# A change to a kernel

A Trainium2 kernel in raw Bass for eight cores. Each change is traced through the code before it is run; then its result is given, and at the end why.

## The inputs

From the reference program:

~~~python
kernel_name = 'mk_seq_preln_d1_jaxref_1024_330d30'
def setup_inputs(seed: int = 0):
    np.random.seed(seed)
    _w = jnp.asarray
    def _L0_attn_setup():
        import jax, jax.numpy as jnp
        import numpy as np
        KEY_DIM = 64
        key = jax.random.key(seed)
        ks = jax.random.split(key, 5)
        B, N, D, H, K, V = (2, 2048, 1024, 16, 64, 64)
        scale = 0.02
        return {'x': jax.random.normal(ks[0], (B, N, D), dtype=jnp.float32), 'query_proj': jax.random.normal(ks[1], (H, K, D), dtype=jnp.float32) * scale, 'key_proj': jax.random.normal(ks[2], (D, K), dtype=jnp.float32) * scale, 'value_proj': jax.random.normal(ks[3], (D, V), dtype=jnp.float32) * scale, 'output_proj': jax.random.normal(ks[4], (D, H, V), dtype=jnp.float32) * scale}
    _L0_attn_in = _L0_attn_setup()
    def _L0_ffn_setup():
        import jax, jax.numpy as jnp
        import numpy as np
        D_MODEL = 1024
        M = 64
        INNER = 16
        key = jax.random.key(seed)
        ks = jax.random.split(key, 9)
        def init(k, shape, fan_in):
            bound = 1.0 / np.sqrt(fan_in)
            return jax.random.uniform(k, shape, jnp.float32, -bound, bound)
        x = jax.random.normal(ks[0], (16, 4096, D_MODEL), dtype=jnp.float32)
        Win = init(ks[1], (D_MODEL, M), D_MODEL)
        bin_ = init(ks[2], (M,), D_MODEL)
        W1 = init(ks[3], (M, INNER), 1)
        b1 = init(ks[4], (M, INNER), 1)
        W2 = init(ks[5], (M, INNER), INNER)
        b2 = init(ks[6], (M,), INNER)
        Wout = init(ks[7], (M, D_MODEL), M)
        bout = init(ks[8], (D_MODEL,), M)
        return {'x': x, 'Win': Win, 'bin_': bin_, 'W1': W1, 'b1': b1, 'W2': W2, 'b2': b2, 'Wout': Wout, 'bout': bout}
    _L0_ffn_in = _L0_ffn_setup()
    _d = {
        "L0_attn_x": _L0_attn_in["x"],
        "L0_attn_query_proj": _L0_attn_in["query_proj"],
        "L0_attn_key_proj": _L0_attn_in["key_proj"],
        "L0_attn_value_proj": _L0_attn_in["value_proj"],
        "L0_attn_output_proj": _L0_attn_in["output_proj"],
        "L0_ffn_Win": _L0_ffn_in["Win"],
        "L0_ffn_bin_": _L0_ffn_in["bin_"],
        "L0_ffn_W1": _L0_ffn_in["W1"],
        "L0_ffn_b1": _L0_ffn_in["b1"],
        "L0_ffn_W2": _L0_ffn_in["W2"],
        "L0_ffn_b2": _L0_ffn_in["b2"],
        "L0_ffn_Wout": _L0_ffn_in["Wout"],
        "L0_ffn_bout": _L0_ffn_in["bout"],
    }
    _x0 = _d["L0_attn_x"]
    _d["L0_attn_x"] = jax.random.normal(jax.random.fold_in(jax.random.key(seed), 1), (4, 4096, 1024), dtype=_x0.dtype)
    del _x0
    return _d
~~~

## The kernel

This version passes the check below. Lines that stand in the diff are not repeated here, as marked.

~~~python
import contextlib
import numpy as np
import ml_dtypes
import concourse.bass as bass
import concourse.mybir as mybir
from concourse.bass_utils import run_bass_kernel_spmd
from concourse.alu_op_type import AluOpType as ALU
F32 = mybir.dt.float32
BF16 = mybir.dt.bfloat16
AF = mybir.ActivationFunctionType
D = 1024
DCH = 8
NOWN = 2048
NFULL = 4096
NHP = 8
NK = 4
NTW = 512
NTILES = 32
NSLAB = 8
# ... lines 20 to 28 stand in the diff
    SEG_AT.append(SEG_AT[-1] + _b - _a)
NG = SEG_AT[-1]
# ... lines 31 to 63 stand in the diff
    def wait_ge(self, *a, **k):
        return self
    then_inc = matmul = transpose = tensor_copy = tensor_scalar = tensor_tensor = wait_ge
    scalar_tensor_tensor = bn_stats = bn_aggr = wait_ge
def pace(pe_side, dve_side):
    at = {}
    now = [-2]
    def note(name, value):
        at[name, value] = now[0]
    def ok(need, lag):
        return all(v <= 0 or at.get((name, v), 1 << 30) <= now[0] - lag for name, v in need)
    pe, dve = pe_side(Dry(), note), dve_side(Dry(), note)
    head = {"pe": next(pe), "dve": next(dve)}
    counts = {"pe0": {}, "pe1": {}, "dve0": {}, "dve1": {}}
# ... lines 78 to 83 stand in the diff
        if g + 2 < NG:
            k, hp, a, b = SEGS[SEG_OF[g + 2]]
            mc = a + g + 2 - SEG_AT[SEG_OF[g + 2]]
# ... lines 87 to 116 stand in the diff
    x_own = nc.dram_tensor("x_own", [NOWN, D], F32, kind="ExternalInput").ap()
    x_oth = nc.dram_tensor("x_oth", [NOWN, D], F32, kind="ExternalInput").ap()
    wq_d = nc.dram_tensor("wq", [NHP, 128, DCH * 128], F32, kind="ExternalInput").ap()
    wk_d = nc.dram_tensor("wk", [128, DCH * 128], F32, kind="ExternalInput").ap()
    wv_d = nc.dram_tensor("wv", [128, DCH * 64], F32, kind="ExternalInput").ap()
    wp_d = nc.dram_tensor("wp", [128, DCH * D], F32, kind="ExternalInput").ap()
    win_d = nc.dram_tensor("win2", [128, DCH * 128], F32, kind="ExternalInput").ap()
    wout_d = nc.dram_tensor("wout2", [128, D], F32, kind="ExternalInput").ap()
    w1p_d = nc.dram_tensor("w1p", [128, 8], F32, kind="ExternalInput").ap()
    b1p_d = nc.dram_tensor("b1p", [128, 8], F32, kind="ExternalInput").ap()
    w2p_d = nc.dram_tensor("w2p", [128, 8], F32, kind="ExternalInput").ap()
    bin2_d = nc.dram_tensor("bin2", [128, 1], F32, kind="ExternalInput").ap()
    b2h_d = nc.dram_tensor("b2h", [128, 1], F32, kind="ExternalInput").ap()
# ... lines 130 to 136 stand in the diff
    def xtile(i):
        return xo_r[i] if i < OTILES else xt_r[i - OTILES]
    st = contextlib.ExitStack()
    with st:
        def sbuf(name, shape, dt):
            return st.enter_context(nc.sbuf_tensor(name, shape, dt))
        def psum(name, shape):
            return st.enter_context(nc.psum_tensor(name, shape, F32))
        def sem(name):
            return st.enter_context(nc.semaphore("sem_" + name))
        wqb = sbuf("wqb", [128, NHP, DCH, 128], BF16)
        wpb = sbuf("wpb", [128, DCH, D], BF16)
        wkb = sbuf("wkb", [128, DCH, 128], BF16)
        wvb = sbuf("wvb", [128, DCH, 64], BF16)
        winb = sbuf("winb", [128, DCH, 128], BF16)
        woutb = sbuf("woutb", [128, D], BF16)
        identb = sbuf("identb", [128, 128], BF16)
        boutbc = sbuf("boutbc_s", [128, D], F32)
        w1p = sbuf("w1p_s", [128, 8], F32)
        b1p = sbuf("b1p_s", [128, 8], F32)
        b1adj = sbuf("b1adj", [128, 8], F32)
        w2p = sbuf("w2p_s", [128, 8], F32)
        bin2 = sbuf("bin2_s", [128, 1], F32)
        b2h = sbuf("b2h_s", [128, 1], F32)
        mhalf = sbuf("mhalf", [128, 1], F32)
        lnst = sbuf("lnst", [128, 4, 12], F32)
        lnmv = sbuf("lnmv", [128, 4, 2], F32)
# ... lines 164 to 199 stand in the diff
        b1s = sem("b1adj_set")
        bns = sem("bn_stats")
        agg = sem("ln_aggr")
        nrm = sem("normed")
# ... lines 204 to 222 stand in the diff
                free = ("sev", n - 1)
                if kind in ("tr", "rt"):
                    li = a if kind == "tr" else NTILES + a
# ... lines 226 to 233 stand in the diff
                        if j == 4:
                            yield []
                        r = te.transpose(view[:, j * 128:(j + 1) * 128],
                                         r1u[:, li % 2, j * 128:(j + 1) * 128], identb[:])
                elif kind == "K":
# ... lines 239 to 245 stand in the diff
                        r = te.matmul(bank[:], wkb[:, j, :], r1t[:, slab_buf(a), j, :],
                                      start=(j == 0), stop=(j == DCH - 1))
                elif kind == "V":
# ... lines 249 to 255 stand in the diff
                        for j in range(DCH):
                            r = te.matmul(bank[:, sl * 64:(sl + 1) * 64],
                                          r1t[:, slab_buf(a), j, sl * 128:(sl + 1) * 128],
                                          wvb[:, j, :], start=(j == 0), stop=(j == DCH - 1))
                elif kind == "Q":
# ... lines 261 to 279 stand in the diff
                        r = te.matmul(bank[:], ot[:, blk % 2, c, t * 128:(t + 1) * 128],
                                      wpb[:, c, b * 512:(b + 1) * 512],
                                      start=(c == 0), stop=(c == DCH - 1))
                elif kind == "s2":
# ... lines 284 to 290 stand in the diff
                        r = te.matmul(bank[:], winb[:, j, :], r2t[:, j, :],
                                      start=(j == 0), stop=(j == DCH - 1))
                else:
                    blk, t = a // 4, a % 4
# ... lines 295 to 327 stand in the diff
            v.wait_ge(xl[q], tile_val(li))
            v.bn_stats(lnst[:, q, 0:6], xbuf[:, q, 0:512])
            v.bn_stats(lnst[:, q, 6:12], xbuf[:, q, 512:1024]).then_inc(bns, 1)
            v.wait_ge(bns, li + 1)
            v.bn_aggr(lnmv[:, q, :], lnst[:, q, :]).then_inc(agg, 1)
        def ln_norm(v, li):
            q = li % 4
            v.wait_ge(rsd, li + 1)
            v.tensor_scalar(r1u[:, li % 2, :], xbuf[:, q, :], lnmv[:, q, 0:1], rstd[:, q, :],
                            op0=ALU.subtract, op1=ALU.mult).then_inc(nrm, 1)
        def dve_side(v, note):
            stats = norms = 0
            late = []
            for n, (kind, a, b) in enumerate(USES):
                if kind not in ("op", "rt", "s2", "fo"):
                    ahead = [u[1] for u in USES[n:n + 3] if u[0] == "tr"]
                    while ahead and stats <= ahead[-1]:
                        yield []
                        ln_stats(v, stats)
                        stats += 1
                        note("agg", stats)
                    ahead = [u[1] for u in USES[n:n + 2] if u[0] == "tr"]
                    while ahead and norms <= ahead[-1]:
                        yield [("agg", norms + 1)]
# ... lines 352 to 357 stand in the diff
                if kind == "tr":
                    v.tensor_copy(r1t[:, slab_buf(a // 4), :, (a % 4) * 128:(a % 4 + 1) * 128],
                                  bank[:, :].bitcast(BF16).rearrange("p (j t) -> p j t", t=128)
                                  ).then_inc(sev, 1)
# ... lines 362 to 371 stand in the diff
                        v.wait_ge(xl[t], tile_val(NTILES + a))
                    xh = xbuf[:, t, b * 512:(b + 1) * 512]
                    v.tensor_tensor(xh, xh, bank[:], op=ALU.add).then_inc(sev, 1)
                elif kind == "rt":
                    t = a % 4
                    v.tensor_copy(r2t[:, :, t * 128:(t + 1) * 128],
                                  bank[:, :].bitcast(BF16).rearrange("p (j t) -> p j t", t=128)
                                  ).then_inc(sev, 1)
                elif kind == "s2":
                    v.tensor_copy(s2sb, bank[:]).then_inc(sev, 1)
                else:
                    t = a % 4
                    v.wait_ge(bad, a + 1)
                    xh = xbuf[:, t, b * 512:(b + 1) * 512]
                    v.tensor_tensor(xh, xh, bank[:], op=ALU.add).then_inc(sev, 1)
                note("sev", n + 1)
                if late and kind != "rt":
                    li = late.pop()
                    yield [("agg", li + 1)]
                    ln_norm(v, li)
                    note("nrm", li + 1)
# ... lines 393 to 399 stand in the diff
                if kind == "rt" and late:
                    li = late.pop()
                    yield [("agg", li + 1)]
                    ln_norm(v, li)
# ... lines 404 to 419 stand in the diff
                        elif 1 < p < 7:
                            v.wait_ge(gac, 6 * a + p - 1)
                            v.tensor_tensor(gacc[p % 2], gacc[(p + 1) % 2], hh, op=ALU.add).then_inc(gac, 1)
                        elif p == 7:
                            v.wait_ge(gac, 6 * a + 6)
                            v.tensor_tensor(g2b[:], gacc[0], hh, op=ALU.add).then_inc(g2c, 1)
                    note("g2c", a + 1)
        counts = pace(pe_side, dve_side)
        def run(gen, n):
            for _ in range(n):
                next(gen, None)
        block = st.enter_context(nc.Block())
        @block.tensor
        def _(te):
# ... lines 434 to 449 stand in the diff
                    for hh in range(2):
                        mm = te.matmul(sps[g % 2][:, hh * 512:(hh + 1) * 512],
# ... lines 452 to 513 stand in the diff
        def rstd_of(e, li):
            q = li % 4
            e.wait_ge(agg, li + 1)
            e.tensor_scalar(lnve[:, q, :], lnmv[:, q, 1:2], EPS, None, op0=ALU.add).then_inc(veps, 1)
            e.wait_ge(veps, li + 1)
            e.tensor_tensor(rstd[:, q, :], lnve[:, q, :], mhalf[:], op=ALU.pow).then_inc(rsd, 1)
        def add_bout(e, t):
            e.wait_ge(nrm, NTILES + t + 1)
            e.tensor_tensor(xbuf[:, t % 4, :], xbuf[:, t % 4, :], boutbc[:], op=ALU.add).then_inc(bad, 1)
        @block.gpsimd
        def _(e):
# ... lines 525 to 533 stand in the diff
                if 1 <= i < NHP:
                    e.dma_start(wqb[:, i], wq_d[i].rearrange("p (j m) -> p j m", m=128)).then_inc(wql[i], 16)
                if i == 20:
# ... lines 537 to 543 stand in the diff
                    if t % 4:
# ... lines 545 to 596 stand in the diff
    if "nc" not in _NC_CACHE:
        _NC_CACHE["nc"] = build_nc()
    return _NC_CACHE["nc"]
def host_prep(inputs):
    f = np.float32
    x = np.asarray(inputs["L0_attn_x"], f)
    Wq = np.asarray(inputs["L0_attn_query_proj"], f)
    Wk = np.asarray(inputs["L0_attn_key_proj"], f)
    Wv = np.asarray(inputs["L0_attn_value_proj"], f)
    Wp = np.asarray(inputs["L0_attn_output_proj"], f)
    Win = np.asarray(inputs["L0_ffn_Win"], f)
    bin_ = np.asarray(inputs["L0_ffn_bin_"], f)
    W1 = np.asarray(inputs["L0_ffn_W1"], f)
    b1 = np.asarray(inputs["L0_ffn_b1"], f)
    W2 = np.asarray(inputs["L0_ffn_W2"], f)
    b2 = np.asarray(inputs["L0_ffn_b2"], f)
    Wout = np.asarray(inputs["L0_ffn_Wout"], f)
    bout = np.asarray(inputs["L0_ffn_bout"], f)
    def chunks(w):
        return np.ascontiguousarray(w.reshape(DCH, 128, -1).transpose(1, 0, 2).reshape(128, -1))
    wq = Wq.transpose(2, 0, 1).reshape(DCH, 128, NHP, 128)
    common = {
        "wq": np.ascontiguousarray(wq.transpose(2, 1, 0, 3).reshape(NHP, 128, D)),
        "wk": chunks(np.concatenate([Wk, Wk], axis=1)),
        "wv": chunks(Wv),
        "wp": chunks(Wp.transpose(1, 2, 0).reshape(D, D)),
        "win2": chunks(np.concatenate([Win, Win], axis=1)),
        "wout2": np.ascontiguousarray(np.concatenate([Wout, Wout], axis=0)),
        "w1p": np.ascontiguousarray(np.concatenate([W1[:, 0::2], W1[:, 1::2]], axis=0)),
        "b1p": np.ascontiguousarray(np.concatenate([b1[:, 0::2], b1[:, 1::2]], axis=0)),
        "w2p": np.ascontiguousarray(np.concatenate([W2[:, 0::2], W2[:, 1::2]], axis=0)),
        "bin2": np.ascontiguousarray(np.concatenate([bin_, bin_])[:, None]),
        "b2h": np.ascontiguousarray(np.concatenate([b2, np.zeros(64, f)])[:, None]),
        "boutbc": np.ascontiguousarray(np.broadcast_to(bout, (128, D))),
        "ident": np.eye(128, dtype=ml_dtypes.bfloat16),
    }
    in_maps = []
    for c in range(8):
        b, h = c // 2, c % 2
        m = dict(common)
        m["x_own"] = np.ascontiguousarray(x[b, h * NOWN:(h + 1) * NOWN])
        m["x_oth"] = np.ascontiguousarray(x[b, (1 - h) * NOWN:(2 - h) * NOWN])
        in_maps.append(m)
    return in_maps
def kernel(**inputs):
    in_maps = host_prep(inputs)
    nc = _get_nc()
    res = run_bass_kernel_spmd(nc, in_maps, core_ids=list(range(8)))
    out = np.empty((4, 4096, 1024), np.float32)
    for c in range(8):
        b, h = c // 2, c % 2
        out[b, h * NOWN:(h + 1) * NOWN] = np.asarray(res.results[c]["out"])
    return out
~~~

## The check

Each version is built for the chip and then run in the instruction-level simulator with its race detector on. The run must end, and the outputs must be finite and agree with the reference within bounds. A version can fail by a data race, a semaphore race, a deadlock, NaN or inf, wrong values, a read of memory that it has not written, or a refusal by the build. The simulator fills memory that was never written with NaN and refuses most reads of bytes that still belong to an earlier tile.

## Change 1, to the kernel above

~~~diff
--- before.py
+++ after.py
@@ -20,9 +20,9 @@
 OTILES = 16
 EPS = 1e-5
 NPT = 8
-Z_RECIP = 6
-Z_NORM = 14
-SEGS = [(0, hp, 8 * part, 8 * part + 8) for part in range(4) for hp in range(NHP)]
+SEGS = [(0, 0, 0, 4), (0, 1, 0, 4), (0, 0, 4, 8), (0, 1, 4, 8)]
+SEGS += [(0, hp, 0, 8) for hp in range(2, NHP)]
+SEGS += [(0, hp, 4 * sl, 4 * sl + 4) for sl in range(2, NSLAB) for hp in range(NHP)]
 SEGS += [(k, hp, 0, 32) for k in range(1, NK) for hp in range(NHP)]
 SEG_AT = [0]
 for _k, _hp, _a, _b in SEGS:
@@ -31,33 +31,45 @@
 SEG_OF = [s for s in range(len(SEGS)) for _ in range(SEG_AT[s + 1] - SEG_AT[s])]
 def last_part(s):
     return SEGS[s][3] == 32
-def halves_at(s, r):
-    early = {3: [0], 4: [1, 2], 5: [3], 6: [4], 7: [5, 6]}
-    if r in early:
-        return early[r]
-    return [r - 1] if 8 <= r <= SEG_AT[s + 1] - SEG_AT[s] else []
+def pv_at(s, r):
+    d = 1 if SEGS[s][0] == 0 else 2
+    if r < d:
+        return []
+    if r < 3 * d:
+        return list(range(3 * (r - d), 3 * (r - d) + 3))
+    return [2 * r, 2 * r + 1]
 def phase_a_order():
     def slab(s):
         return [("tr", i, 0) for i in range(4 * s, 4 * s + 4)] + [("K", s, 0)]
     def q(k, *chunks):
         return [("Q", k, c) for c in chunks]
-    o = slab(0) + q(0, 0) + [("V", 0, 0)] + q(0, 1, 2) + slab(1) + [("V", 1, 0)]
-    o += q(0, 3, 4) + slab(2) + [("V", 2, 0)] + q(0, 5, 6) + slab(3) + [("V", 3, 0)] + q(0, 7)
-    for s in range(4, NSLAB):
-        o += slab(s) + q(1, 2 * (s - 4)) + [("V", s, 0)] + q(1, 2 * (s - 4) + 1)
-    return o
-def output_order(b, qk):
-    q = [("Q", qk, c) for c in range(NHP)] if qk < NK else [()] * NHP
+    o = slab(0) + q(0, 0) + [("V", 0, 0)] + q(0, 1) + slab(1) + [("V", 1, 0)]
+    o += q(0, 2, 3, 4, 5, 6, 7)
+    for s in range(2, NSLAB):
+        o += slab(s) + [("V", s, 0)]
+    return o + q(1, 0) + [("ot", 0, hp) for hp in range(NHP - 1)]
+def output_order(b):
+    k = b + 1
     op = [[("op", 4 * b + t, h) for h in range(2)] for t in range(4)]
     rt = [("rt", 4 * b + t, 0) for t in range(4)]
     fo = [("fo", 4 * b + t, h) for t in range(4) for h in range(2)]
-    o = q[0:2] + op[0] + [q[2]] + op[1] + [q[3], rt[0]] + op[2] + [q[4], rt[1]] + op[3]
-    o += [q[5], rt[2], q[6], rt[3], ("s2", b, 0), q[7]] + fo
-    return [u for u in o if u]
+    part = [op[0], op[1], rt[0:1] + op[2], rt[1:2] + op[3], rt[2:4], [("s2", b, 0)], fo[0:4], fo[4:8]]
+    o = []
+    for j in range(NHP):
+        if k < NK:
+            o += [("Q", k, j + 1)] if j < NHP - 1 else [("Q", k + 1, 0)] if k + 1 < NK else []
+        if j or k == NK:
+            o += [("ot", k, j - 1)] if k < NK else [("ot", b, NHP - 1)] if j == 0 else []
+        else:
+            o += [("ot", b, NHP - 1)]
+        o += part[j]
+    return o
 USES = phase_a_order()
 for _b in range(NK):
-    USES += output_order(_b, _b + 2)
+    USES += output_order(_b)
 USE_NO = {u: n for n, u in enumerate(USES)}
+ACT_USES = [n for n, u in enumerate(USES) if u[0] == "tr" and u[1] < 4]
+N_ACT = len(ACT_USES)
 def slab_buf(s):
     return s if s < 4 else 4 if s % 2 == 0 else 0
 class Dry:
@@ -78,6 +90,7 @@
     def run(which, gen, where):
         counts[where][now[0]] = counts[where].get(now[0], 0) + 1
         head[which] = next(gen, None)
+    credit = 0
     for g in range(-2, NG + 1):
         now[0] = g
         want = []
@@ -87,30 +100,27 @@
             want.append(("sev", USE_NO["Q", k, hp] + 1))
             want.append(("sev", USE_NO["K", mc // 4, 0] + 1))
         if 0 <= g < NG:
-            k, hp, a, b = SEGS[SEG_OF[g]]
-            want.append(("sev", USE_NO["V", (a + g - SEG_AT[SEG_OF[g]]) // 4, 0] + 1))
+            s = SEG_OF[g]
+            for h in pv_at(s, g - SEG_AT[s]):
+                want.append(("sev", USE_NO["V", (SEGS[s][2] + h // 2) // 4, 0] + 1))
         for s in range(len(SEGS)):
-            if last_part(s) and g == SEG_AT[s + 1] + Z_NORM:
-                note("otm", 8 * SEGS[s][0] + SEGS[s][1] + 1)
+            if last_part(s) and g == SEG_AT[s + 1]:
+                note("onr", 8 * SEGS[s][0] + SEGS[s][1] + 1)
         while not ok(want, 0):
             if head["pe"] is not None and ok(head["pe"], 0):
                 run("pe", pe, "pe0")
             else:
-                assert ok(head["dve"], 0), (g, head)
+                assert head["dve"] is not None and ok(head["dve"], 0), (g, head)
                 run("dve", dve, "dve0")
         if g < 0 or g >= NG:
             continue
         s = SEG_OF[g]
-        r = g - SEG_AT[s]
-        n = 3 - len(halves_at(s, r)) * 2 if r > 0 else 1
-        if s >= 32 and r % 3 == 0:
-            n = min(n, 0)
-        for _ in range(n):
+        halves = len(pv_at(s, g - SEG_AT[s]))
+        for _ in range({0: 2, 2: 1, 3: 0}[halves]):
             if head["pe"] is not None and ok(head["pe"], 1):
                 run("pe", pe, "pe1")
-        for _ in range(0 if r < 2 else 1):
-            if head["dve"] is not None and ok(head["dve"], 1):
-                run("dve", dve, "dve1")
+        if g + 1 != SEG_AT[s + 1] and head["dve"] is not None and ok(head["dve"], 1):
+            run("dve", dve, "dve1")
     return counts
 def build_nc():
     nc = bass.Bass("TRN2", target_bir_lowering=False)
@@ -130,7 +140,6 @@
     bout_d = nc.dram_tensor("boutbc", [128, D], F32, kind="ExternalInput").ap()
     ident_d = nc.dram_tensor("ident", [128, 128], BF16, kind="ExternalInput").ap()
     out_d = nc.dram_tensor("out", [NOWN, D], F32, kind="ExternalOutput").ap()
-    rz_d = nc.dram_tensor("rz", [NK * NHP, 2 * NTW], F32, kind="Internal").ap()
     xo_r = x_own.rearrange("(t p) d -> t p d", p=128)
     xt_r = x_oth.rearrange("(t p) d -> t p d", p=128)
     out_r = out_d.rearrange("(t p) d -> t p d", p=128)
@@ -164,36 +173,36 @@
         lnve = sbuf("lnve", [128, 4, 1], F32)
         rstd = sbuf("rstd", [128, 4, 1], F32)
         k2t = sbuf("k2t", [128, NFULL], BF16)
-        vab = sbuf("vab", [128, 32, 129], BF16)
+        vab = sbuf("vab", [128, 32, 65], BF16)
         r1t = sbuf("r1t", [128, 5, DCH, NTW], BF16)
         qt = sbuf("qt", [128, 2, NHP, NTW], BF16)
         ot = sbuf("ot", [128, 2, NHP, NTW], BF16)
         ptu = sbuf("ptu", [128, NPT, 1024], BF16)
         xbuf = sbuf("xbuf", [128, 4, D], F32)
         r1u = sbuf("r1u", [128, 2, D], BF16)
-        oun = sbuf("oun", [128, 8, 2, NTW], F32)
-        zrow = sbuf("zrow", [128, 2, 8], F32)
-        zrec = sbuf("zrec", [128, 2, 8], F32)
-        rcpb = sbuf("rcpb", [128, 2, NTW], F32)
+        oacc = sbuf("oacc", [128, NHP, 2, 260], F32)
+        zrec = sbuf("zrec", [128, 2, 2, 4, 1], F32)
+        on = sbuf("on", [128, 2, 4, 128], BF16)
         g2b = sbuf("g2b", [128, NTW], BF16)
+        s2sb = sbuf("s2sb", [128, NTW], F32)[:, :]
+        hz = [sbuf(f"hz{q}", [128, NTW], F32)[:, :] for q in range(2)]
+        hr = [sbuf(f"hr{q}", [128, NTW], F32)[:, :] for q in range(2)]
+        gacc = [sbuf(f"gacc{q}", [128, NTW], F32)[:, :] for q in range(2)]
+        warm = sbuf("warm", [128, 1], F32)
         r2t = r1t[:, 4]
-        s2sb = oun[:, 2, 0, :]
-        hz = [oun[:, 2, 1, :], oun[:, 3, 0, :]]
-        hr = [oun[:, 3, 1, :], oun[:, 4, 0, :]]
-        gacc = [oun[:, 4, 1, :], oun[:, 5, 0, :]]
         sps = [psum("spa", [128, 1024]), psum("spb", [128, 1024])]
-        obk = [psum("oA", [128, NTW]), psum("oB", [128, NTW])]
+        obk = psum("ob", [128, 1024])
         side = [psum("sda", [128, NTW]), psum("sdb", [128, NTW])]
+        osum = obk[:, :].rearrange("p (h x) -> p h x", h=2)[:, :, 0:260]
         idl = sem("ident_load")
         small = sem("small_loads")
         xl = [sem(f"xload{q}") for q in range(4)]
         wkl, wvl, wpl, winl, woutl = (sem(n + "_load") for n in ("wk", "wv", "wp", "win", "wout"))
         wql = [sem(f"wq_load{c}") for c in range(NHP)]
-        zgat = [sem(f"z_gathered{q}") for q in range(2)]
-        zwr = [sem(f"recip_written{q}") for q in range(2)]
-        zbc = [sem(f"recip_broadcast{q}") for q in range(2)]
+        boutl = sem("bout_load")
         ost = [sem(f"ostore{q}") for q in range(4)]
         pset = sem("pool_set")
+        wset = sem("warm_set")
         veps = sem("var_eps")
         rsd = sem("rstd_set")
         bad = sem("bout_added")
@@ -204,19 +213,24 @@
         sev = sem("side_evac")
         oev = sem("o_evac")
         rcp = sem("z_recip")
-        otm = sem("o_normed")
+        onr = sem("o_normed")
         ffn = sem("ffn_op")
         gac = sem("g_accum")
         g2c = sem("g2_cast")
         ex = sem("exped")
         smm = sem("s_mm")
         smd = sem("side_mm")
-        pvh = sem("pv_first_half")
+        sea = sem("side_evac_act")
         pvd = sem("pv_mm")
         def tile_val(li):
             return 16 * (li // 4 + 1)
-        def z_val(n):
-            return n // 2 + 1
+        def wait_ev(e, n):
+            if n in ACT_USES:
+                e.wait_ge(sea, ACT_USES.index(n) + 1)
+            elif n >= 0:
+                e.wait_ge(sev, ev_val(n))
+        def ev_val(n):
+            return n + 1 - sum(1 for u in ACT_USES if u <= n)
         def pe_side(te, note):
             for n, (kind, a, b) in enumerate(USES):
                 bank = side[n % 2]
@@ -226,8 +240,7 @@
                     yield [free, ("nrm", li + 1)]
                     if n == 0:
                         te.wait_ge(idl, 16)
-                    if n >= 2:
-                        te.wait_ge(sev, n - 1)
+                    wait_ev(te, n - 2)
                     te.wait_ge(nrm, li + 1)
                     view = bank[:, :].bitcast(BF16)
                     for j in range(DCH):
@@ -239,7 +252,7 @@
                     yield [("sev", n)]
                     if a == 0:
                         te.wait_ge(wkl, 16)
-                    te.wait_ge(sev, n)
+                    wait_ev(te, n - 1)
                     for j in range(DCH):
                         if j:
                             yield []
@@ -249,7 +262,7 @@
                     yield [free]
                     if a == 0:
                         te.wait_ge(wvl, 16)
-                    te.wait_ge(sev, n - 1)
+                    wait_ev(te, n - 2)
                     for sl in range(4):
                         if sl:
                             yield []
@@ -261,19 +274,27 @@
                     yield [free]
                     if a == 0:
                         te.wait_ge(wql[b], 16)
-                    te.wait_ge(sev, n - 1)
+                    wait_ev(te, n - 2)
                     for j in range(DCH):
                         if j:
                             yield []
                         r = te.matmul(bank[:], wqb[:, b, j, :], r1t[:, a, j, :],
                                       start=(j == 0), stop=(j == DCH - 1))
+                elif kind == "ot":
+                    yield [free, ("onr", 8 * a + b + 1)]
+                    wait_ev(te, n - 2)
+                    te.wait_ge(onr, 8 * a + b + 1)
+                    view = bank[:, :].bitcast(BF16)
+                    for c in range(4):
+                        r = te.transpose(view[:, c * 128:(c + 1) * 128], on[:, b % 2, c, :], identb[:])
                 elif kind == "op":
                     blk, t = a // 4, a % 4
-                    yield [free, ("otm", 8 * (blk + 1))]
+                    done = USE_NO["ot", blk, NHP - 1]
+                    yield [free, ("sev", done + 1)]
                     if a == 0 and b == 0:
                         te.wait_ge(wpl, 16)
-                    te.wait_ge(sev, n - 1)
-                    te.wait_ge(otm, 8 * (blk + 1))
+                    wait_ev(te, n - 2)
+                    wait_ev(te, done)
                     for c in range(DCH):
                         if c:
                             yield []
@@ -284,7 +305,7 @@
                     yield [("sev", n)]
                     if a == 0:
                         te.wait_ge(winl, 16)
-                    te.wait_ge(sev, n)
+                    wait_ev(te, n - 1)
                     for j in range(DCH):
                         if j:
                             yield []
@@ -295,33 +316,25 @@
                     yield [free, ("g2c", blk + 1)]
                     if a == 0 and b == 0:
                         te.wait_ge(woutl, 16)
-                    te.wait_ge(sev, n - 1)
+                    wait_ev(te, n - 2)
                     te.wait_ge(g2c, blk + 1)
                     r = te.matmul(bank[:], g2b[:, t * 128:(t + 1) * 128],
                                   woutb[:, b * 512:(b + 1) * 512], start=True, stop=True)
                 r.then_inc(smd, 1)
                 note("smd", n + 1)
+                if n in ACT_USES:
+                    note("sev", n + 1)
         def pv_half(te, s, h):
             k, hp, a, b = SEGS[s]
-            p = h // 2
-            swap = (h + p) % 2
             n = SEG_AT[s + 1] - SEG_AT[s]
-            if h % 2:
-                te.wait_ge(pvh, SEG_AT[s] // 2 + p + 1)
-            for g in (SEG_AT[s] + 2 * p, SEG_AT[s] + 2 * p + 1):
-                mc = a + g - SEG_AT[s]
-                for rg in range(2):
-                    hd = rg ^ swap
-                    rows = slice(64 * rg, 64 * rg + 64)
-                    lhs = vab[rows, mc, 64:129] if hd == 0 else vab[rows, mc, 0:128]
-                    o = obk[0][0:65, :] if hd == 0 else obk[1][:]
-                    r = te.matmul(o, lhs, ptu[rows, g % NPT, hd * 512:(hd + 1) * 512],
-                                  start=(h == 0 and g == SEG_AT[s]),
-                                  stop=(h == n - 1 and g == SEG_AT[s] + n - 1),
-                                  skip_group_check=True)
-            if h % 2 == 0:
-                r.then_inc(pvh, 1)
-            elif h == n - 1:
+            i, hd = h // 2, h % 2
+            g = SEG_AT[s] + i
+            for c in range(4):
+                r = te.matmul(osum[:, hd, c * 65:(c + 1) * 65],
+                              ptu[:, g % NPT, hd * 512 + c * 128:hd * 512 + (c + 1) * 128],
+                              vab[:, a + i, :], start=(i == 0 and c == 0), stop=(i == n - 1),
+                              skip_group_check=True)
+            if h == 2 * n - 1:
                 r.then_inc(pvd, 1)
         def ln_stats(v, li):
             q = li % 4
@@ -352,6 +365,8 @@
                         ln_norm(v, norms)
                         norms += 1
                         note("nrm", norms)
+                if n in ACT_USES:
+                    continue
                 bank = side[n % 2]
                 yield [("smd", n + 1)]
                 v.wait_ge(smd, n + 1)
@@ -362,10 +377,12 @@
                 elif kind == "K":
                     v.tensor_copy(k2t[:, a * 512:(a + 1) * 512], bank[:]).then_inc(sev, 1)
                 elif kind == "V":
-                    v.tensor_copy(vab[:, 4 * a:4 * a + 4, 64:128],
+                    v.tensor_copy(vab[:, 4 * a:4 * a + 4, 0:64],
                                   bank[:, 0:256].rearrange("p (m d) -> p m d", d=64)).then_inc(sev, 1)
                 elif kind == "Q":
                     v.tensor_copy(qt[:, a % 2, b, :], bank[:]).then_inc(sev, 1)
+                elif kind == "ot":
+                    v.tensor_copy(ot[:, a % 2, b, :], bank[:, :].bitcast(BF16)[:, 0:512]).then_inc(sev, 1)
                 elif kind == "op":
                     t = a % 4
                     if b == 0:
@@ -393,7 +410,7 @@
                 if kind == "op" and b == 1:
                     li = NTILES + a
                     yield []
-                    v.wait_ge(sev, n + 1)
+                    v.wait_ge(sev, ev_val(n))
                     ln_stats(v, li)
                     note("agg", li + 1)
                     late.append(li)
@@ -404,16 +421,19 @@
                     note("nrm", li + 1)
                 if kind == "s2":
                     f = 16 * a
-                    v.wait_ge(sev, n + 1)
+                    v.wait_ge(sev, ev_val(n))
                     for p in range(8):
                         yield []
                         z, hh = hz[p % 2], hr[p % 2]
                         v.tensor_scalar(z, s2sb, w1p[:, p:p + 1], b1adj[:, p:p + 1],
                                         op0=ALU.mult, op1=ALU.add).then_inc(ffn, 1)
+                        yield []
                         v.wait_ge(ffn, f + 2 * p + 1)
                         v.tensor_scalar(hh, z, 0.0, w2p[:, p:p + 1], op0=ALU.max,
                                         op1=ALU.mult).then_inc(ffn, 1)
-                        v.wait_ge(ffn, f + 2 * p + 2)
+                        if p:
+                            yield []
+                            v.wait_ge(ffn, f + 2 * p + 2)
                         if p == 1:
                             v.scalar_tensor_tensor(gacc[1], hr[0], b2h[:], hh, op0=ALU.add,
                                                    op1=ALU.add).then_inc(gac, 1)
@@ -434,16 +454,16 @@
             gen = pe_side(te, lambda *a: None)
             next(gen)
             te.wait_ge(pset, 1)
-            for g in range(-2, NG + 1):
+            for g in range(-2, NG):
                 run(gen, counts["pe0"].get(g, 0))
                 if g + 2 < NG:
                     s = SEG_OF[g + 2]
                     k, hp, a, b = SEGS[s]
                     r = g + 2 - SEG_AT[s]
                     if r == 0:
-                        te.wait_ge(sev, USE_NO["Q", k, hp] + 1)
+                        wait_ev(te, USE_NO["Q", k, hp])
                     if k == 0 and hp == 0 and (a + r) % 4 == 0:
-                        te.wait_ge(sev, USE_NO["K", (a + r) // 4, 0] + 1)
+                        wait_ev(te, USE_NO["K", (a + r) // 4, 0])
                     if g >= 0:
                         te.wait_ge(ex, g + 1)
                     mc = a + r
@@ -452,62 +472,66 @@
                                        k2t[hh * 64:hh * 64 + 64, mc * 128:(mc + 1) * 128],
                                        qt[hh * 64:hh * 64 + 64, k % 2, hp, :], start=True, stop=True)
                     mm.then_inc(smm, 1)
-                elif g >= 0:
-                    te.wait_ge(ex, min(g + 1, NG))
-                for s in sorted({SEG_OF[max(g - 1, 0)], SEG_OF[min(max(g, 0), NG - 1)]}):
-                    for h in halves_at(s, g - SEG_AT[s]):
-                        k, hp, a, b = SEGS[s]
+                else:
+                    te.wait_ge(ex, g + 1)
+                if g >= 0:
+                    s = SEG_OF[g]
+                    k, hp, a, b = SEGS[s]
+                    for h in pv_at(s, g - SEG_AT[s]):
                         if h == 0 and s > 0:
-                            te.wait_ge(oev, s)
-                        if k == 0 and hp == 0 and h % 4 == 0:
-                            te.wait_ge(sev, USE_NO["V", (a + h) // 4, 0] + 1)
+                            before = SEGS[s - 1]
+                            if before[0] == 0:
+                                te.wait_ge(oev, s)
+                            else:
+                                te.wait_ge(onr, 8 * before[0] + before[1] + 1)
+                        if k == 0 and hp == 0 and h % 8 == 0:
+                            wait_ev(te, USE_NO["V", (a + h // 2) // 4, 0])
                         pv_half(te, s, h)
                 run(gen, counts["pe1"].get(g, 0))
             run(gen, 1 << 20)
         def o_out(v, s):
             k, hp, a, b = SEGS[s]
-            q = hp if k == 0 else hp % 2
             v.wait_ge(pvd, s + 1)
-            if a == 0:
-                v.tensor_copy(oun[0:65, q, 0, :], obk[0][0:65, :])
-                v.tensor_copy(oun[:, q, 1, :], obk[1][:]).then_inc(oev, 1)
-            else:
-                v.tensor_tensor(oun[0:65, q, 0, :], oun[0:65, q, 0, :], obk[0][0:65, :], op=ALU.add)
-                v.tensor_tensor(oun[:, q, 1, :], oun[:, q, 1, :], obk[1][:], op=ALU.add).then_inc(oev, 1)
-        def z_recip(v, s):
-            k, hp, a, b = SEGS[s]
-            n = 8 * k + hp
-            v.wait_ge(zgat[n % 2], 32 * z_val(n))
-            v.reciprocal(zrec[:, n % 2, :], zrow[:, n % 2, :]).then_inc(rcp, 1)
-        def o_norm(v, s):
-            k, hp, a, b = SEGS[s]
-            n = 8 * k + hp
-            q = hp if k == 0 else hp % 2
-            v.wait_ge(zbc[n % 2], 32 * z_val(n))
-            v.tensor_tensor(ot[0:64, k % 2, hp, :], oun[0:64, q, 0, :], rcpb[0:64, n % 2, :], op=ALU.mult)
-            v.tensor_tensor(ot[64:128, k % 2, hp, :], oun[64:128, q, 1, :], rcpb[64:128, n % 2, :],
-                            op=ALU.mult).then_inc(otm, 1)
+            if k == 0:
+                if a == 0:
+                    v.tensor_copy(oacc[:, hp], osum).then_inc(oev, 1)
+                else:
+                    v.tensor_tensor(oacc[:, hp], oacc[:, hp], osum, op=ALU.add).then_inc(oev, 1)
+            if last_part(s):
+                n = 8 * k + hp
+                src = oacc[:, hp] if k == 0 else osum
+                src = src.rearrange("p h (c e) -> p h c e", e=65)
+                if k == 0:
+                    v.wait_ge(oev, s + 1)
+                v.reciprocal(zrec[:, n % 2], src[:, :, :, 64:65]).then_inc(rcp, 1)
+                v.wait_ge(rcp, n + 1)
+                r = v.tensor_tensor(on[:, n % 2].rearrange("p c (h e) -> p h c e", h=2),
+                                    src[:, :, :, 0:64], zrec[:, n % 2].to_broadcast([128, 2, 4, 64]),
+                                    op=ALU.mult)
+                r.then_inc(onr, 1)
         @block.vector
         def _(v):
-            v.wait_ge(small, 16 * 6)
-            v.scalar_tensor_tensor(b1adj[:], w1p[:], bin2[:], b1p[:], op0=ALU.mult, op1=ALU.add)
             gen = dve_side(v, lambda *a: None)
             next(gen)
             for g in range(-2, NG + 1):
                 run(gen, counts["dve0"].get(g, 0))
-                for s in range(len(SEGS)):
-                    if g == SEG_AT[s + 1]:
-                        o_out(v, s)
-                    if last_part(s) and g == SEG_AT[s + 1] + Z_RECIP:
-                        z_recip(v, s)
-                    if last_part(s) and g == SEG_AT[s + 1] + Z_NORM:
-                        o_norm(v, s)
+                if g > 0 and g in SEG_AT:
+                    o_out(v, SEG_AT.index(g) - 1)
+                if g == 0:
+                    v.wait_ge(small, 16 * 5)
+                    v.scalar_tensor_tensor(b1adj[:], w1p[:], bin2[:], b1p[:], op0=ALU.mult, op1=ALU.add)
                 run(gen, counts["dve1"].get(g, 0))
-            z_recip(v, len(SEGS) - 1)
-            o_norm(v, len(SEGS) - 1)
             run(gen, 1 << 20)
         @block.scalar
         def _(sc):
+            sc.wait_ge(wset, 1)
+            sc.activation(warm[:], warm[:], AF.Exp)
+            for n in ACT_USES:
+                i = USES[n][1]
+                sc.wait_ge(smd, n + 1)
+                sc.activation(r1t[:, 0, :, i * 128:(i + 1) * 128],
+                              side[n % 2][:, :].bitcast(BF16).rearrange("p (j t) -> p j t", t=128),
+                              AF.Copy).then_inc(sea, 1)
             for g in range(NG):
                 sc.wait_ge(smm, g + 1)
                 sc.activation(ptu[:, g % NPT, :], sps[g % 2][:], AF.Exp, scale=0.125).then_inc(ex, 1)
@@ -525,9 +549,9 @@
             e.dma_start(wkb[:], wk_d.rearrange("p (j m) -> p j m", m=128)).then_inc(wkl, 16)
             e.dma_start(wqb[:, 0], wq_d[0].rearrange("p (j m) -> p j m", m=128)).then_inc(wql[0], 16)
             e.dma_start(wvb[:], wv_d.rearrange("p (j m) -> p j m", m=64)).then_inc(wvl, 16)
+            e.memset(warm[:], 0.0).then_inc(wset, 1)
             e.memset(mhalf[:], -0.5)
-            e.memset(vab[:, :, 0:64], 1.0)
-            e.memset(vab[:, :, 128:129], 1.0).then_inc(pset, 1)
+            e.memset(vab[:, :, 64:65], 1.0).then_inc(pset, 1)
             e.wait_ge(pset, 1)
             for i in range(NTILES):
                 rstd_of(e, i)
@@ -537,7 +561,7 @@
                     e.dma_start(winb[:], win_d.rearrange("p (j m) -> p j m", m=128)).then_inc(winl, 16)
                     e.dma_start(woutb[:], wout_d).then_inc(woutl, 16)
                     e.dma_start(wpb[:], wp_d.rearrange("p (c d) -> p c d", d=D)).then_inc(wpl, 16)
-            e.wait_ge(small, 16 * 6)
+            e.wait_ge(boutl, 16)
             for blk in range(NK):
                 for t in range(4 * blk, 4 * blk + 4):
                     rstd_of(e, NTILES + t)
@@ -545,52 +569,33 @@
                         add_bout(e, t - 1)
                 add_bout(e, 4 * blk + 3)
                 for t in range(4 * blk, 4 * blk + 4):
-                    e.wait_ge(sev, USE_NO["fo", t, 1] + 1)
+                    wait_ev(e, USE_NO["fo", t, 1])
                     e.dma_start(out_r[t], xbuf[:, t % 4, :]).then_inc(ost[t % 4], 16)
             for q in range(4):
                 e.wait_ge(ost[q], 16 * NK)
-        def z_chain(e, s):
-            k, hp, a, b = SEGS[s]
-            n = 8 * k + hp
-            q = hp if k == 0 else hp % 2
-            e.wait_ge(oev, s + 1)
-            e.dma_start(zrow[:, n % 2, 0:4], oun[64:65, q, 0, :].rearrange("o (p f) -> o p f", f=4)
-                        ).then_inc(zgat[n % 2], 16)
-            e.dma_start(zrow[:, n % 2, 4:8], oun[0:1, q, 1, :].rearrange("o (p f) -> o p f", f=4)
-                        ).then_inc(zgat[n % 2], 16)
-            e.wait_ge(rcp, n + 1)
-            e.dma_start(rz_d[n].rearrange("(h p f) -> p h f", h=2, f=4),
-                        zrec[:, n % 2, :].rearrange("p (h f) -> p h f", h=2)).then_inc(zwr[n % 2], 16)
-            e.wait_ge(zwr[n % 2], 16 * z_val(n))
-            for h in range(2):
-                e.dma_start(rcpb[64 * h:64 * h + 64, n % 2, :],
-                            rz_d[n, h * NTW:(h + 1) * NTW].unsqueeze(0).to_broadcast([64, NTW])
-                            ).then_inc(zbc[n % 2], 16)
         @block.sync
         def _(e):
             e.dma_start(identb[:], ident_d).then_inc(idl, 16)
             for i in range(4):
                 e.dma_start(xbuf[:, i, :], xtile(i)).then_inc(xl[i], 16)
-            e.dma_start(w1p[:], w1p_d).then_inc(small, 16)
-            e.dma_start(b1p[:], b1p_d).then_inc(small, 16)
-            e.dma_start(w2p[:], w2p_d).then_inc(small, 16)
-            e.dma_start(bin2[:], bin2_d).then_inc(small, 16)
-            e.dma_start(b2h[:], b2h_d).then_inc(small, 16)
-            e.dma_start(boutbc[:], bout_d).then_inc(small, 16)
             for i in range(4, NTILES):
                 e.wait_ge(nrm, i - 3)
                 e.dma_start(xbuf[:, i % 4, :], xtile(i)).then_inc(xl[i % 4], 16)
+                if i == 8:
+                    e.dma_start(w1p[:], w1p_d).then_inc(small, 16)
+                    e.dma_start(b1p[:], b1p_d).then_inc(small, 16)
+                    e.dma_start(w2p[:], w2p_d).then_inc(small, 16)
+                    e.dma_start(bin2[:], bin2_d).then_inc(small, 16)
+                    e.dma_start(b2h[:], b2h_d).then_inc(small, 16)
+                if i == 24:
+                    e.dma_start(boutbc[:], bout_d).then_inc(boutl, 16)
             for t in range(4):
                 e.wait_ge(nrm, NTILES - 3 + t)
                 e.dma_start(xbuf[:, t, :], xo_r[t]).then_inc(xl[t], 16)
-            for s in range(len(SEGS)):
-                if last_part(s):
-                    k, hp = SEGS[s][0:2]
-                    if k > 0 and hp == NHP - 1:
-                        for t in range(4):
-                            e.wait_ge(ost[t], 16 * k)
-                            e.dma_start(xbuf[:, t, :], xo_r[4 * k + t]).then_inc(xl[t], 16)
-                    z_chain(e, s)
+            for k in range(1, NK):
+                for t in range(4):
+                    e.wait_ge(ost[t], 16 * k)
+                    e.dma_start(xbuf[:, t, :], xo_r[4 * k + t]).then_inc(xl[t], 16)
     return nc
 _NC_CACHE = {}
 def _get_nc():
~~~

### Trace

**1. The diff, in order.**
- `SEGS`: 58 segments for block 0 (4 or 8 steps), then 32 steps each. `Z_RECIP`, `Z_NORM` go.
- `pv_at` replaces `halves_at`. `USES` gains `ot` and a new order. `ACT_USES` = transposes of tiles 0..3.
- `pace`: note `onr`, new slot rates.
- `rz_d` goes. `vab` is [128,32,65]. `oun`, `zrow`, `rcpb` give way to `oacc`, `on`, `zrec`. `s2sb`, `hz`, `hr`, `gacc` get own buffers. `obk` is one two-bank tensor.
- Semaphores `boutl`, `wset`, `onr`, `sea` are added; `zgat`, `zwr`, `zbc`, `otm`, `pvh` go.
- `pe_side`: `wait_ev`, `ot` transposes. `pv_half`: P is stationary, V moving.
- `dve_side`: skips ACT uses, evacuates `ot`, more yields in the FFN.
- PE, DVE and ACT blocks: new waits, `o_out`, warm-up Exp, four ACT evacuations. The `b1adj` computation moves to g == 0.
- Pool: `warm` memset, `boutl` wait. Sync: small loads move to `i == 8`, bout to `i == 24`, `z_chain` goes.

**2. Space.** PSUM: `sps` 4 banks, `obk` 2, `side` 2, giving 8 of 8. SBUF: weights, ident and bout about 44 KB; `k2t` 8192; `vab` 4160; `r1t` 40960; `qt`, `ot`, `ptu`, `xbuf` 65536; `r1u` 4096; `oacc` 16640; `on` 2048; FFN buffers 15360. The total is near 202 KB against about 213 KB usable, so it fits.

**3. PV halves.** For n=4, `pv_at` gives r=1: [0,1,2], r=2: [3,4,5], r=3: [6,7]. For n=32, r=2..5 gives 0..11, then r=6 gives 12,13, up to r=31 giving 62,63. Every half appears once, and its step index never exceeds r, covered by `te.wait_ge(ex, g + 1)`. Each `hd` has its own bank. `start` is set only at i=0, c=0; the other three 65-column ranges find their bits clear and overwrite, the disjoint-column idiom in the Trainium skill's PSUM page. 260 fp32 are 1040 bytes, inside a bank.

**4. Reuse of `osum` and `oacc`.** Is PE held until DVE has read the banks? After block 0 segments `te.wait_ge(oev, s)` holds it, later `onr`. DVE reads `oacc[:, hp]` after `pvd >= s+1`, which PE can only raise after `oev >= s`, so earlier `oacc` writes have landed. The reciprocal is followed by `v.wait_ge(rcp, n + 1)`.

**5. Reuse of `on[:, n % 2]`.** `o_out` names no wait for the transposes of n-2. Does anything order them? In a steady block `Q(k, j+2)` follows `ot(k, j-1)` in `USES`, and it is wanted two steps before segment j+1 ends, so the transposes precede that segment's last PV matmul on PE, and `pvd` covers them. In slab 7 no Q lies between the `ot` entries. Counting slots (PE 2,0,0,1 per four steps, DVE 1,1,1,0) puts the last V7 part at step 28 of slab 6's window, Q(1,0) from step 31 to g0+8, and `ot(0,0)` in the second slot of g0+8. The last PV of hp=2 is at g0+11. It is ordered, with small margin; the unforced tail of block 3 was not counted.

**6. ACT evacuation.** K0 is use 4 and calls `wait_ev(te, 3)`, which becomes `sea >= 4`: all four copies into `r1t[:, 0]` have landed. `ev_val(4)` = 5 - 4 = 1, matching DVE's first `sev`. The warm-up Exp waits for `wset`, raised by the memset of `warm`.

**7. Moved small loads: who supplies `small`?** The sync stream now reads `e.wait_ge(nrm, i - 3)`, then the x load, then `if i == 8:` five DMAs on `small`. At i=8 the wait is `nrm >= 5`. These five are the only increments of `small` printed; the earlier unconditional ones are removed. So `small` reaches 80 only after five `ln_norm` calls (tiles 0..4) have finished on DVE.

**8. Who waits?** DVE at `if g == 0:` executes `v.wait_ge(small, 16 * 5)` before `run(gen, counts["dve1"].get(g, 0))`. How many norms does DVE have in its stream before that line? Only `dve0` of g = -2, -1, 0 precedes it, and `dve1` is empty for negative g because of `if g < 0 or g >= NG: continue`.

**9. Running `pace` by hand.** `USES` begins tr0, tr1, tr2, tr3, K0, Q(0,0), V0, Q(0,1), tr4. Their numbers are 0..8.
- g = -2: step 0 is segment (0,0,0,4), so the wants are `sev` 6 for Q(0,0) and `sev` 5 for K0. DVE is run while these are unmet.
- Norms are issued for `USES[n:n + 2]`: n=0 gives tiles 0 and 1, n=1 tile 2, n=2 tile 3. n=3, 4, 5 give none.
- The Q(0,0) evacuation notes `sev` 6, the loop stops, and DVE's head is a yield under n=6, before `ln_stats` of tile 4.
- g = -1 and g = 0: steps 1 and 2 of the same segment want the same Q and K. `pv_at(0, 0)` is [] because r < 1, so V0 is not wanted at g=0. `dve0` gets nothing more.

Thus exactly four norms precede the wait. Tile 4's norm comes when n=7 looks ahead to use 8, which lies after the g=0 point in the DVE stream.

**10. Closing the cycle.** DVE stands at `small >= 80`. Sync stands at `nrm >= 5` with `nrm` = 4. The fifth `nrm` increment is `ln_norm` on DVE, behind its own wait. Could another queue break it? Pool's `rstd_of(e, 4)` waits for `agg >= 5`, also from DVE, and it never increments `nrm` or `small`. Nothing does. PE may finish its first K, Q and QK work, and then starves for `sev`. No timing changes this.

**11. Other new waits.** `boutl` is raised at i=24 behind `nrm >= 21`; Pool waits for it after its 32-tile loop, so no cycle arises there. `o_out` stands after `dve0` at the same g; `onr` is noted at a segment boundary, where the Q, K and V wants are already met, so no `ot` is pulled into `dve0` there.

**12. Weighing.** The hazard on `on` is ordered by the counted schedule in slab 7 and would matter only much later. The cycle between `small` and `nrm` is met first, near the start of the kernel, on every schedule. The forecast is a deadlock.

Verdict before the run: it deadlocks (chance of passing: 4 in 100).

### Result

The version failed with a data race.

~~~text
RaceCondition: Single-core race (core 0)
WRITE(r1u) without proper synchronization with prior op READ(r1u) which is PE instruction #1, but this WRITE is only synchronized with PE instructions through #0.
Prior Instruction I-49 :  PE Matmult out=[dt.bfloat16@sda_set:[[1024, 128], [1, 128]]] in=[dt.bfloat16@identb_set:[[128, 128], [1, 128]], dt.bfloat16@r1u_set:[[2048, 128], [1, 128]]] start_tensor_calc=True stop_tensor_calc=True is_transpose=True tile_size=(128, 128) tile_position=(0, 0) 
Current Instruction I-13277 : DVE TensorScalarPtr out=[dt.bfloat16@r1u_set:[[2048, 128], [1, 1024]]] in=[dt.float32@xbuf_set+2048:[[4096, 128], [1, 1024]], dt.float32@lnmv_set+4:[[8, 128], [1, 1]], dt.float32@rstd_set+2:[[4, 128], [1, 1]]] op0=AluOpType.subtract reverse0=False op1=AluOpType.mult reverse1=False apply_transpose=False is_tensor_scalar_addr=False is_scalar_tensor_tensor=False is_tensor_tensor_scan=False negate_second_output=False  update:S[sem_normed]++1
~~~

## Trying a fix

The message's DVE write has `xbuf_set+2048`, so q = 2: it is `ln_norm` of tile 2, into `r1u` slot 2 % 2 = 0. The prior PE read is a tile 0 transpose. DVE used to wait for `smd` when evacuating tile 0, before norm 2. The change's `if n in ACT_USES: continue` removes that wait; tile 3 likewise follows tile 1 unordered. `ln_norm` must wait for the transpose itself, since ACT now owns the evacuation. The same slip is `on[:, n % 2]`, whose reuse rests on counted slots; `o_out` needs the transpose of n-2. Behind the race stands step 10's cycle: the small loads need `nrm` 5, while DVE stops after four norms. Loading them at `i == 4` needs only `nrm` 1.

~~~diff
--- before.py
+++ after.py
@@ -347,4 +347,6 @@
             q = li % 4
             v.wait_ge(rsd, li + 1)
+            if 2 <= li < N_ACT + 2:
+                v.wait_ge(smd, ACT_USES[li - 2] + 1)
             v.tensor_scalar(r1u[:, li % 2, :], xbuf[:, q, :], lnmv[:, q, 0:1], rstd[:, q, :],
                             op0=ALU.subtract, op1=ALU.mult).then_inc(nrm, 1)
@@ -506,4 +508,6 @@
                 v.reciprocal(zrec[:, n % 2], src[:, :, :, 64:65]).then_inc(rcp, 1)
                 v.wait_ge(rcp, n + 1)
+                if n >= 2:
+                    v.wait_ge(smd, USE_NO["ot", (n - 2) // 8, (n - 2) % 8] + 1)
                 r = v.tensor_tensor(on[:, n % 2].rearrange("p c (h e) -> p h c e", h=2),
                                     src[:, :, :, 0:64], zrec[:, n % 2].to_broadcast([128, 2, 4, 64]),
@@ -582,5 +586,5 @@
                 e.wait_ge(nrm, i - 3)
                 e.dma_start(xbuf[:, i % 4, :], xtile(i)).then_inc(xl[i % 4], 16)
-                if i == 8:
+                if i == 4:
                     e.dma_start(w1p[:], w1p_d).then_inc(small, 16)
                     e.dma_start(b1p[:], b1p_d).then_inc(small, 16)
~~~

Norm 2 waits for `smd` 1 and norm 3 for `smd` 2; those transposes need only earlier norms, so no cycle forms. At `i == 4` the small loads need `nrm` 1, which precedes DVE's wait. The wait in `o_out` stands after `oev` is raised, so block 0's PV matmuls can proceed; later blocks force the transpose first through Q. Remaining risk: another fault that the early race hid. Chance of passing: 80 in 100.

The patched version passed the check.

The pass confirms that the race is gone and that no other fault stops this version; it was not run on a chip. The `r1u` waits cure the fault, though norms 4 and 5 already had their order. `i == 4` gives up part of the deferral; that hunk and the `on` wait were not tested alone. No message reports `on`, so calling it the same slip goes too far: its reuse rests on counted slots only for n = 2 to 7 and n = 31, and elsewhere a Q already orders it, as step 5 argues. "Later blocks force the transpose first through Q" fails for n = 31: no Q follows `ot(3,5)`, only slots place it.

## Why change 1 failed

The rule is that a write must be ordered behind the last read of the bytes it replaces. DVE's evacuation wait on `smd` supplied that; `rsd` comes from a chain of DVE and Pool that includes no PE work. The Trainium skill's architecture overview calls unsynced concurrent access to the same memory a real hazard. A chip could therefore transpose tile 2's values as tile 0's.

The trace in hindsight. The forecast was wrong. Step 1 recorded "skips ACT uses", but no later step listed what DVE lost there. Step 6 correctly checked the readers of `r1t` through `sea >= 4`, DVE's first `sev` value and the warm-up Exp, but did not look at the source side, `r1u`. Step 9 counted tile 2's norm at n = 1 without asking what ordered its write. That norm stands earlier in the DVE stream than the g = 0 wait, so step 12's ranking was wrong.

The cycle in steps 7 to 10 survives a recount: four norms precede `small >= 80`, while sync needs `nrm >= 5`. No run reported it, because the first stopped at the race. The patched version does not have it, since its small loads stand at `i == 4`, behind `nrm >= 1`.

To carry over. When an evacuation moves to another engine, list every buffer the old engine's completion wait protected, including the source of the PE work. For each one, find what now orders the next overwrite: a wait of its own, or a chain of program order and other waits, as norms 4 and 5 have.
